# A change to a kernel

A Trainium2 kernel in raw Bass. Each change is traced through the code before it is run; then its result is given, and at the end why.

## The inputs

From the reference program:

~~~python
kernel_name = 'mk_hybrid_d1_jaxref_r8_079c1e'
~~~

The reference program's inputs, by name, type and shape:

~~~text
L0_attn_a_x: float32 [16, 512, 128]
L0_attn_a_norm_w: float32 [128]
L0_attn_a_in_proj_w: float32 [512, 128]
L0_attn_a_conv_w: float32 [256, 4]
L0_attn_a_conv_b: float32 [256]
L0_attn_a_x_proj_w: float32 [40, 256]
L0_attn_a_dt_w: float32 [256, 8]
L0_attn_a_dt_b: float32 [256]
L0_attn_a_A_log: float32 [256, 16]
L0_attn_a_Dp: float32 [256]
L0_attn_a_out_proj_w: float32 [128, 256]
L0_attn_a_ff_w1: float32 [128, 128]
L0_attn_a_ff_b1: float32 [128]
L0_attn_a_ff_w2: float32 [128, 128]
L0_attn_a_ff_b2: float32 [128]
L0_attn_a_ff_ln_w: float32 [128]
L0_attn_a_ff_ln_b: float32 [128]
L0_attn_b_W_in: float32 [128, 128]
L0_attn_b_b_in: float32 [128]
L0_attn_b_B_mat: float32 [128, 16]
L0_attn_b_C_mat: float32 [16, 128]
L0_attn_b_W_B: float32 [128, 128]
L0_attn_b_b_B: float32 [128]
L0_attn_b_W_D: float32 [128, 128]
L0_attn_b_b_D: float32 [128]
L0_attn_b_W_out: float32 [128, 128]
L0_attn_b_b_out: float32 [128]
L0_attn_b_W_ig: float32 [128, 16]
L0_attn_b_b_ig: float32 [16]
L0_attn_b_W_fg: float32 [128, 16]
L0_attn_b_b_fg: float32 [16]
L0_attn_b_gamma: float32 [128]
L0_attn_b_beta: float32 [128]
L0_ffn_w_q: float32 [128, 1024]
L0_ffn_keys: float32 [8, 32, 2, 64]
L0_ffn_w_down: float32 [8192, 128]
L0_ffn_w_up: float32 [8192, 128]
~~~

## The kernel

This version passes the check below. Parts that the changes do not touch are left out, as marked.

~~~python
from contextlib import ExitStack
import concourse.bass as bass
from concourse import mybir
ALU = mybir.AluOpType
ACT = mybir.ActivationFunctionType
F32 = mybir.dt.float32
BF16 = mybir.dt.bfloat16
I32 = mybir.dt.int32
U32 = mybir.dt.uint32
AX_X = mybir.AxisListType.X
P = 128
NB, T = 16, 512
NT = T // P
DI = 256
NH = DI // P
NS = 16
NK = 4
DR = 8
HEADS, KEYS, DK = 8, 32, 64
GR = 2 * HEADS
SIM = GR * KEYS
EPS = 1e-5
EXP_AND_LN = "natural_log_exp_and_others"
GELU_AND_TANH = "gelu_and_others"
SILU = "silu_and_others"
SIGMOID = "sigmoid_and_others"
BC = 2 * NS
PART = (0, 64, 96)
DT0 = 32
IG, FG, BX = 0, 32, 64
NDA = 4
NBC = 3
NP = 4
NCR = 1
BUFFER = [n % NP for n in range(NS)]
HALF = NT // 2
SPREAD = [(0, 0)] + [x for n in range(NS) for x in ((0, n + 1), (1, n)) if x[1] < NS]
LEAD = 3
PRE, CORE, POST = "pre", "core", "post"
OFFSET = {PRE: 1, CORE: 0, POST: -1}
DEPTH = 4
LAST_ITERATION = NB - 1 + DEPTH
LOOP_FROM, LOOP_TO = 5, 15
TURN = 4 * NS
SLOTS = {
    "pe_turn_x": (PRE, (5,)),
    "pe_conv": (PRE, (14, 18, 21, 26)),
    "pe_xproj": (PRE, (32,)),
# ... lines 49 to 128 left out
LAST_SLOTS = {
# ... lines 130 to 188 left out
POOL_STATES = (1, 9, 11)
DVE_STATES = tuple(n for n in range(NS) if n not in POOL_STATES)
def offset(phase, slot):
    return OFFSET[phase] - slot // TURN
def due(stage, i, q, slot):
    phase, slots = SLOTS[stage]
    last = isinstance(i, int) and i >= NB and stage in LAST_SLOTS
    for k, own in enumerate(slots):
        new = LAST_SLOTS[stage][1][k] if last else own
        both = last and i == NB and new // TURN < own // TURN
        for x in (own, new) if both else (new,):
            o = offset(phase, x)
            assert -DEPTH <= o <= OFFSET[phase] and new // TURN <= own // TURN
            if x % TURN == slot and (not isinstance(i, int) or 0 <= i + o < NB):
                yield i + o, (q + o) % 2, k
def at(b, per, k=0):
    return b * per + (k + 1)
def later(b):
    return not (isinstance(b, int) and b == 0)
def second(b):
    return not (isinstance(b, int) and b < 2)
def phases(i):
    return {p for p, o in OFFSET.items() if p != POST and 0 <= i + o < NB}
def run_pipeline(eng, iteration):
    iteration(-1, 1, phases(-1))
    for i in range(LOOP_FROM):
        iteration(i, i % 2, phases(i))
    every = {PRE, CORE}
    with eng.Fori(LOOP_FROM, LOOP_TO - 1, 2) as i:
        iteration(i, LOOP_FROM % 2, every)
        iteration(i + 1, 1 - LOOP_FROM % 2, every)
    for i in range(LOOP_TO, LAST_ITERATION + 1):
        iteration(i, i % 2, phases(i))
def build(nc, A):
    with ExitStack() as ctx:
        def sb(name, shape, dt=F32):
            return ctx.enter_context(nc.sbuf_tensor(name, shape, dt))
        def sem(name):
            return ctx.enter_context(nc.semaphore(name))
        ident = sb("ident", [P, P])
        pick = sb("pick", [P, BC], BF16)
        w_taps = sb("w_taps", [P, NK, DI])
        w_res = sb("w_res", [P, DI])
        w_xproj = sb("w_xproj", [P, NH, P])
        w_dt = sb("w_dt", [P, DI])
        w_out = sb("w_out", [P, NH, P])
        w_ff1 = sb("w_ff1", [P, P])
        w_ff2 = sb("w_ff2", [P, P])
        w_xp = sb("w_xp", [P, P])
        w_gate = sb("w_gate", [P, P])
        w_c = sb("w_c", [P, P])
        w_d = sb("w_d", [P, P])
        w_y = sb("w_y", [P, P])
        w_sim = sb("w_sim", [P, SIM])
# ... lines 243 to 247 left out
        decay = sb("decay", [P, NH, NS])
        norm_w = sb("norm_w", [P, 1])
        conv_b = sb("conv_b", [P, NH])
        dt_b = sb("dt_b", [P, NH])
        d_skip = sb("d_skip", [P, NH])
        b_ff1 = sb("b_ff1", [P, 1])
        b_ff2 = sb("b_ff2", [P, 1])
        b_xp = sb("b_xp", [P, 1])
        b_y = sb("b_y", [P, 1])
        b_xpy = sb("b_xpy", [P, 1])
        b_d = sb("b_d", [P, 1])
        b_gate = sb("b_gate", [P, 1])
        b_wb = sb("b_wb", [P, 1])
        b_bx = sb("b_bx", [P, 1])
        b_mat = sb("b_mat", [P, NS])
        eps = sb("eps", [P, 1])
# ... lines 264 to 267 left out
        xrT = sb("xrT", [P, NK - 1 + T])
        ucs = [sb(f"ucs{q}", [P, 2 * NH, T]) for q in range(2)]
        dbl = sb("dbl", [P, T])
        split = [sb(f"split{q}", [P, T], BF16) for q in range(2)]
# ... lines 272 to 276 left out
        dA = sb("dA", [P, NDA, NH, T])
# ... lines 278 to 289 left out
        xpT, gates = (sb(n, [P, T]) for n in ("xpT", "gates"))
# ... lines 291 to 327 left out
        bcast = [ctx.enter_context(nc.psum_tensor(f"bcast{k}", [P, 1, T], F32)) for k in range(NBC)]
        ysum = ctx.enter_context(nc.psum_tensor("ysum", [P, NH, T], F32))
        bank = [ctx.enter_context(nc.psum_tensor(f"bank{k}", [P, T], F32)) for k in range(3)]
        weights_in = sem("weights_in")
        cleared = sem("cleared")
        made = sem("made")
        folded = sem("folded")
        x_loaded = sem("x_loaded")
# ... lines 336 to 339 left out
        p_scale = sem("p_scale")
# ... lines 341 to 410 left out
        wq_t = tmp1[0:DK, 0:GR * P].rearrange("c (g d) -> c g d", g=GR)
        key_t = tmp2[0:DK, 0:SIM].rearrange("c (g k) -> c g k", g=GR)
        in_t = tmp2[:, 512:1024]
        wb_t = tmp2[:, 1024:1024 + P]
        taps = tmp3[:, 0:NK * DI].rearrange("p (k d) -> p k d", k=NK)
        rank_i = e1.rows[:, 3, 0:2, :].rearrange("p a b -> p (a b)").bitcast(I32)
        def everywhere(row):
            return row.partition_broadcast(P)
        loads = [
            (in_t, A["in_proj_t"]), (wq_t, A["wq_t"]), (key_t, A["key_t"]), (wb_t, A["wb_t"]),
            (taps.rearrange("p k d -> p (k d)"), everywhere(A["taps"])),
            (ln_w[:], everywhere(A["ln_w"])), (ln_b[:], everywhere(A["ln_b"])),
            (gamma[:], everywhere(A["gamma"])), (beta[:], everywhere(A["beta"])),
            (w_out[:], A["out_t"]), (w_ff1[:], A["ff1_t"]),
            (w_ff2[:], A["ff2_t"]), (w_xp[:], A["W_in"]),
            (w_d[:], A["W_D"]),
            (w_y[:], A["W_out"]), (decay[:], A["A_log"]), (norm_w[:], A["norm_w"]),
            (conv_b[:], A["conv_b"]), (dt_b[:], A["dt_b"]), (d_skip[:], A["Dp"]), (b_ff1[:], A["b1"]),
            (b_ff2[:], A["b2"]), (b_xp[:], A["b_in"]), (b_y[:], A["b_out"]), (b_d[:], A["b_D"]),
            (b_wb[:], A["b_B"]), (b_mat[:], A["B_mat"]),
        ]
        padded_loads = [
            (w_xproj[:, :, DT0:DT0 + DR], A["xproj_t"][:, :, 0:DR]), (w_dt[DT0:DT0 + DR, :], A["dt_w_t"]),
            (w_gate[:, IG:IG + NS], A["W_ig"]), (w_gate[:, FG:FG + NS], A["W_fg"]),
            (w_c[IG:IG + NS, :], A["C_mat"]), (b_gate[IG:IG + NS, :], A["b_ig"]),
            (b_gate[FG:FG + NS, :], A["b_fg"]),
        ] + [(w_xproj[:, :, r:r + BC], A["xproj_t"][:, :, DR:DR + BC]) for r in PART]
        LOADS = len(loads) + len(padded_loads)
        with nc.Block() as setup:
            @setup.sync
            def _(sp):
                sp.dma_start(x_in[:], A["x"][0]).then_inc(x_loaded, 16)
                for dst, src in loads[0::2]:
                    sp.dma_start(dst, src).then_inc(weights_in, 16)
                sp.wait_ge(cleared, 1)
                for dst, src in padded_loads[0::2]:
                    sp.dma_start(dst, src).then_inc(weights_in, 16)
            @setup.gpsimd
            def _(pool):
                pool.memset(ident[:], 0.0).then_inc(made, 1)
                pool.wait_ge(made, 1)
                pool.affine_select(out=ident[:], in_=ident[:], compare_op=ALU.not_equal, fill=1.0, base=0,
                                   pattern=[[-1, P]], channel_multiplier=1).then_inc(made, 1)
                pool.iota(rank_i, pattern=[[0, GR], [-1, KEYS]], base=KEYS, channel_multiplier=0).then_inc(made, 1)
            @setup.vector
            def _(dve):
                for tile in (w_xproj, w_dt, w_gate, w_c, b_gate, gates, dA, xrT, split[0], split[1], dbl):
                    nc.vector.memset(tile[:], 0.0)
                nc.vector.memset(eps[:], EPS).then_inc(cleared, 1)
                dve.wait_ge(made, 3)
                nc.vector.tensor_copy(rank_rev[:], rank_i)
                dve.wait_ge(cleared, 1)
                nc.vector.tensor_tensor(pick[:], ident[:, 0:BC], ident[:, PART[1]:PART[1] + BC],
                                        ALU.add).then_inc(cleared, 1)
                dve.wait_ge(cleared, 2)
                nc.vector.tensor_tensor(pick[:], pick[:], ident[:, PART[2]:PART[2] + BC], ALU.add)
                dve.wait_ge(weights_in, 16 * LOADS)
                nc.vector.tensor_scalar(in_t, in_t, norm_w[:, 0:1], None, ALU.mult).then_inc(cleared, 1)
                dve.wait_ge(cleared, 3)
                nc.vector.tensor_copy(w_res[:], in_t[:, DI:2 * DI])
                for k in range(NK):
                    nc.vector.tensor_tensor(w_taps[:, k, :], in_t[:, 0:DI], taps[:, k, :], ALU.mult)
                nc.vector.tensor_tensor(b_xpy[:], b_xp[:], b_y[:], ALU.add)
                dve.wait_ge(folded, 1)
                nc.vector.tensor_copy(w_sim[:], bank[0][:])
                nc.vector.tensor_copy(w_gate[:, BX:BX + NS], bank[1][:, 0:NS])
                nc.vector.tensor_copy(b_bx[0:NS, :], bank[1][0:NS, NS:NS + 1]).then_inc(cleared, 1)
                dve.wait_ge(folded, 2)
                nc.vector.tensor_tensor(b_ff1[:], b_ff1[:], bank[2][:, 0:1], ALU.subtract)
                nc.vector.tensor_tensor(b_d[:], b_d[:], bank[2][:, 1:2], ALU.subtract)
                nc.vector.tensor_tensor(b_gate[0:FG + NS, :], b_gate[0:FG + NS, :], bank[2][0:FG + NS, 2:3], ALU.subtract)
                nc.vector.tensor_tensor(b_bx[0:NS, :], b_bx[0:NS, :], bank[2][BX:BX + NS, 2:3],
                                        ALU.subtract).then_inc(cleared, 1)
            @setup.scalar
            def _(act):
                for dst, src in loads[1::2]:
                    act.dma_start(dst, src).then_inc(weights_in, 16)
                act.wait_ge(cleared, 1)
                for dst, src in padded_loads[1::2]:
                    act.dma_start(dst, src).then_inc(weights_in, 16)
                act.wait_ge(weights_in, 16 * LOADS)
                nc.scalar.activation(decay[:], decay[:], ACT.Exp).then_inc(p_scale, 1)
                act.wait_ge(p_scale, 1)
                nc.scalar.mul(decay[:], decay[:], -1.0).then_inc(p_scale, 1)
            @setup.tensor
            def _(pe):
                pe.wait_ge(weights_in, 16 * LOADS)
                for g in range(GR):
                    nc.tensor.matmul(bank[0][:, g * KEYS:(g + 1) * KEYS], wq_t[:, g, :], key_t[:, g, :],
                                     start=True, stop=True, skip_group_check=True)
                nc.tensor.matmul(bank[1][:, 0:NS], wb_t, b_mat[:], start=True, stop=True, skip_group_check=True)
                nc.tensor.matmul(bank[1][0:NS, NS:NS + 1], b_mat[:], b_wb[:], start=True, stop=True,
                                 skip_group_check=True).then_inc(folded, 1)
                nc.tensor.matmul(bank[2][:, 0:1], w_ff1[:], b_ff2[:], start=True, stop=True, skip_group_check=True)
                nc.tensor.matmul(bank[2][:, 1:2], w_d[:], b_y[:], start=True, stop=True, skip_group_check=True)
                pe.wait_ge(cleared, 4)
                nc.tensor.matmul(bank[2][:, 2:3], w_gate[:], b_y[:], start=True, stop=True,
                                 skip_group_check=True).then_inc(folded, 1)
        P_SCALE0 = 2
        def multiplied(c, n):
            if n in POOL_STATES:
                return pool_read, at(c, len(POOL_STATES), POOL_STATES.index(n))
            return read_out, at(c, len(DVE_STATES), DVE_STATES.index(n))
        def spread_used(c, k):
            w, n = SPREAD[k]
            if w == 0:
                return fed, at(c, NS, n)
            if n in POOL_STATES:
                return c_kept, at(c, len(POOL_STATES), POOL_STATES.index(n))
            return multiplied(c, n)
        block = ctx.enter_context(nc.Block())
        @block.sync
        def _(sp):
            def iteration(i, q, has):
                b = {p: i + o for p, o in OFFSET.items()}
                if PRE in has:
                    n = b[PRE]
                    if later(n):
                        sp.wait_ge(p_normed, at(n - 1, 1))
                        sp.wait_ge(p_kept, at(n - 1, 1))
                    if later(n):
                        sp.dma_start(x_in[:], A["x"][n]).then_inc(x_loaded, 16)
                for slot in range(TURN):
                    for m, r, _ in due("sp_xres", i, q, slot):
                        if later(m):
                            sp.wait_ge(x1_done, at(m - 1, 1))
                        sp.dma_start(x_res[:].rearrange("p (a d) -> p a d", a=NT),
                                     A["x"][m]).then_inc(xres_loaded, 16)
                    for m, r, _ in due("sp_store", i, q, slot):
                        sp.wait_ge(e2.added, at(m, 2, 1))
                        sp.dma_start(A["y"][m], x3[r][:]).then_inc(stored, 16)
            run_pipeline(sp, iteration)
            sp.wait_ge(stored, 16 * NB)
        @block.tensor
        def _(pe):
            busy, half_done = {}, set()
            def claim(k, i):
                assert k not in half_done
                if k in busy:
                    s, per, nth, off = busy[k]
                    pe.wait_ge(s, at(i + off, per, nth))
            def fill(k, i, m, stage, step, s, per, nth=0):
                phase, slots = SLOTS[stage]
                busy[k] = (s, per, nth, m - i if isinstance(i, int) else offset(phase, slots[step]))
            def turn(k, src, s):
                for t in range(NT):
                    mm = nc.tensor.transpose(bank[k][:, t * P:(t + 1) * P], src[:, t, :], ident[:])
                mm.then_inc(s, 1)
            def experts_sim(e, k, i, m, stage, t):
                claim(k, i)
                if t == 0:
                    pe.wait_ge(e.turned_sb, at(m, 1))
                nc.tensor.matmul(bank[k][:], e.xnT[:, t * P:(t + 1) * P], w_sim[:], start=True,
                                 stop=True).then_inc(e.sim, 1)
                fill(k, i, m, stage, t, e.masked, NT, t)
            def experts_sum(e, k, i, m, stage, half, residual):
# ... lines 567 to 571 left out
                else:
                    pe.wait_ge(e.added, at(m, 2, 0))
                nc.tensor.matmul(total, ident[:], residual[:, tiles, :], start=True, stop=False,
                                 skip_group_check=True)
                pe.wait_ge(e.scaled, at(m, NT, (half + 1) * HALF - 1))
                for h in range(HEADS):
                    mm = nc.tensor.matmul(total, ident[:], e.rows[:, tiles, h, P:2 * P], start=False,
                                          stop=(h == HEADS - 1), skip_group_check=True)
                mm.then_inc(e.summed, 1)
                if half == 1:
                    half_done.remove(k)
                    fill(k, i, m, stage, half, e.added, 2, 1)
            def iteration(i, q, has):
                for k in busy:
                    s, per, nth, off = busy[k]
                    busy[k] = (s, per, nth, off - 1)
                b = {p: i + o for p, o in OFFSET.items()}
                def spread(c, part, k):
                    w, n = SPREAD[k]
                    if k == 0:
                        pe.wait_ge(split_done, at(c, 1))
                    if k >= NBC:
                        pe.wait_ge(*spread_used(c, k - NBC))
                    elif later(c):
                        pe.wait_ge(*spread_used(c - 1, max(x for x in range(2 * NS) if x % NBC == k)))
                    r = w * NS + n
                    nc.tensor.matmul(bcast[k % NBC][:, 0, :], pick[:, r:r + 1].to_broadcast([P, P]), part[:],
                                     start=True, stop=True).then_inc((b_spread, c_spread)[w], 1)
                for slot in range(TURN):
                    n, part = divmod(slot, TURN // NS)
# ... lines 602 to 621 left out
                    for m, r, _ in due("pe_turn_x", i, q, slot):
                        claim(0, i)
                        pe.wait_ge(p_normed, at(m, 1))
                        turn(0, xr, p_turned)
                        fill(0, i, m, "pe_turn_x", 0, p_turned_sb, 1)
                    for m, r, k in due("pe_conv", i, q, slot):
                        claim(0, i)
                        if k == 0:
                            pe.wait_ge(p_turned_sb, at(m, 1))
                        if k < NH:
                            for tap in range(NK):
                                mm = nc.tensor.matmul(bank[0][:], w_taps[:, tap, k * P:(k + 1) * P],
# ... lines 634 to 639 left out
                    for m, r, _ in due("pe_xproj", i, q, slot):
                        claim(0, i)
                        pe.wait_ge(silu_done, at(m, 1))
                        for j in range(NH):
                            mm = nc.tensor.matmul(bank[0][:], w_xproj[:, j, :], ucs[r][:, j, :],
# ... lines 645 to 647 left out
                    for m, r, k in due("pe_dt", i, q, slot):
                        claim(0, i)
                        if k == 0:
                            pe.wait_ge(dbl_sb, at(m, 1))
                        nc.tensor.matmul(bank[0][:], w_dt[:, k * P:(k + 1) * P], dbl[:], start=True,
                                         stop=True).then_inc(dt_mm, 1)
                        fill(0, i, m, "pe_dt", k, dt_sb, NH, k)
                    for m, r, _ in due("pe_turn_e2", i, q, slot):
                        claim(0, i)
                        pe.wait_ge(e2.normed, at(m, 1))
                        turn(0, e2.xn, e2.turned)
                        fill(0, i, m, "pe_turn_e2", 0, e2.turned_sb, 1)
                    if PRE in has and slot == TURN - 1:
                        for k in range(1, NBC):
                            spread(b[PRE], split[1 - q], k)
                    for m, r, _ in due("pe_out", i, q, slot):
                        claim(1, i)
                        pe.wait_ge(y_gated, at(m, 1))
                        pe.wait_ge(p_kept, at(m, 1))
                        for j in range(NH):
                            nc.tensor.matmul(bank[1][:], w_out[:, j, :], ucs[r][:, j, :], start=(j == 0),
# ... lines 669 to 735 left out
        def _(act):
            table = [None]
            def needs(name):
                if table[0] != name:
                    act.preload_act_table_set(name)
                    table[0] = name
            def inverse_root(var, ln, out, logged, ln_at, done):
                nc.scalar.activation(ln[:], var, ACT.Ln, bias=eps[:, 0:1]).then_inc(logged, 1)
                act.wait_ge(logged, ln_at)
                nc.scalar.activation(out[:], ln[:], ACT.Exp, scale=-0.5).then_inc(done, 1)
            def normalise(dst, src, scale, offset, s):
                for t in range(NT):
                    op = nc.scalar.activation(dst[:, t, :], src[:, t, :], ACT.Identity, scale=scale[:, t:t + 1],
                                              bias=offset[:, t:t + 1])
                op.then_inc(s, 1)
            def tokens(k):
                return bank[k][:].rearrange("p (t d) -> p t d", t=NT)
            def experts_rstd(e, m):
                needs(EXP_AND_LN)
                act.wait_ge(e.stats, at(m, 2, 1))
                inverse_root(e.mv[:, :, 1], e.ln, e.rs, e.logged, at(m, 1), e.rstd)
            def experts_turned(e, k, m):
                act.wait_ge(e.turned, at(m, 1))
                nc.scalar.activation(e.xnT[:], bank[k][:], ACT.Copy).then_inc(e.turned_sb, 1)
            def experts_gelu(e, m, half):
                tiles = slice(half * HALF, (half + 1) * HALF)
                needs(GELU_AND_TANH)
                act.wait_ge(e.dotted, at(m, NT, (half + 1) * HALF - 1))
                nc.scalar.activation(e.act[:, tiles, :], e.dot[:, tiles, :], ACT.Gelu).then_inc(e.gelu, 1)
            def experts_out(e, k, dst, m, half):
                tiles = slice(half * HALF, (half + 1) * HALF)
                act.wait_ge(e.summed, at(m, 2, half))
                nc.scalar.activation(dst[:, tiles, :], tokens(k)[:, tiles, :], ACT.Copy).then_inc(e.added, 1)
            def experts_scale(e, m, t):
                if t % HALF == 0:
                    act.wait_ge(e.weighed, at(m, 2, t // HALF))
                for h in range(HEADS):
                    row = e.rows[:, t, h, P:2 * P]
                    op = nc.scalar.activation(row, row, ACT.Copy, scale=e.coef[:, t, h:h + 1])
                op.then_inc(e.scaled, 1)
            def iteration(i, q, has):
                b = {p: i + o for p, o in OFFSET.items()}
                def decays_of(n):
                    c = b[CORE]
                    needs(EXP_AND_LN)
                    if n == 0:
                        act.wait_ge(delta_done, at(c, 1))
                    if n >= NDA:
                        act.wait_ge(scanned, at(c, NS, n - NDA))
                    elif later(c):
                        act.wait_ge(scanned, at(c - 1, NS, NS + n - NDA))
                    for j in range(NH):
                        op = nc.scalar.activation(dA[:, n % NDA, j, 1:T], delta[q][:, j, 1:T], ACT.Exp,
                                                  scale=decay[:, j, n:n + 1])
                    op.then_inc(decays, 1)
                for slot in range(TURN):
                    n, part = divmod(slot, TURN // NS)
                    if CORE in has and part == 0:
                        for k in range(LEAD + 1) if n == 0 else [n + LEAD] if n + LEAD < NS else []:
                            decays_of(k)
                        if n in POOL_STATES:
# ... lines 797 to 800 left out
                            elif later(c):
                                act.wait_ge(pool_read, at(c - 1, len(POOL_STATES), len(POOL_STATES) + k - NCR))
                            nc.scalar.activation(c_row[:, k % NCR, :], bcast[SPREAD.index((1, n)) % NBC][:, 0, :],
                                                 ACT.Copy).then_inc(c_kept, 1)
# ... lines 805 to 809 left out
                        needs(EXP_AND_LN)
                        act.wait_ge(p_square, at(m, 2, 1))
                        inverse_root(m20[:], ln0, rr0, p_logged, at(m, 2, 1), p_rstd)
                    for m, r, _ in due("act_out", i, q, slot):
                        act.wait_ge(a_out, at(m, 1))
                        if later(m):
                            act.wait_ge(x1_done, at(m - 1, 1))
                        nc.scalar.activation(outT[:], bank[1][:], ACT.Identity,
                                             bias=b_ff2[:, 0:1]).then_inc(a_out_sb, 1)
                    for m, r, _ in due("act_tanh", i, q, slot):
                        needs(GELU_AND_TANH)
                        act.wait_ge(b_y_mm, at(m, 1))
                        nc.scalar.activation(xnbT[:], bank[2][:], ACT.Tanh, bias=b_d[:, 0:1]).then_inc(b_y_sb, 1)
                    for m, r, k in due("act_gelu_e1", i, q, slot):
                        experts_gelu(e1, m, k)
# ... lines 825 to 934 left out
        def _(dve):
            def statistics(src, st, mv, s, base):
                for t in range(NT):
                    op = nc.vector.bn_stats(st[:, t, :], src[:, t, :])
                op.then_inc(s, 1)
                dve.wait_ge(s, base)
                nc.vector.memset(idle_dve[:], 0.0)
                for t in range(NT):
                    op = nc.vector.bn_aggr(mv[:, t, :], st[:, t, :])
                op.then_inc(s, 1)
            def tokens(k):
                return bank[k][:].rearrange("p (t d) -> p t d", t=NT)
            def negative_mean(out, mv, scale, s):
                nc.vector.scalar_tensor_tensor(out=out[:], in0=mv[:, :, 0], scalar=-1.0, in1=scale[:],
                                               op0=ALU.mult, op1=ALU.mult).then_inc(s, 1)
            def normalise(dst, src, mv, scale, s):
                for t in range(NT):
                    op = nc.vector.tensor_scalar(dst[:, t, :], src[:, t, :], mv[:, t, 0:1], scale[:, t:t + 1],
                                                 ALU.subtract, ALU.mult)
                op.then_inc(s, 1)
# ... lines 955 to 988 left out
            def experts_dot(e, n, t):
                dve.wait_ge(e.fetched[t], (n + 1) * (16 * HEADS))
                for h in range(HEADS):
                    row = e.rows[:, t, h, 0:P]
                    op = nc.vector.tensor_tensor_reduce(row, row, e.xn[:, t, :], 1.0, 0.0, ALU.mult, ALU.add,
                                                        e.dot[:, t, h:h + 1])
                op.then_inc(e.dotted, 1)
            def experts_weigh(e, n, half):
                tiles = slice(half * HALF, (half + 1) * HALF)
                dve.wait_ge(e.gelu, at(n, 2, half))
                nc.vector.scalar_tensor_tensor(out=e.coef[:, tiles, :], in0=e.score[:, tiles, :], scalar=0.0,
                                               in1=e.act[:, tiles, :], op0=ALU.max,
                                               op1=ALU.mult).then_inc(e.weighed, 1)
            def iteration(i, q, has):
                b = {p: i + o for p, o in OFFSET.items()}
                def spread_tile(w, n):
                    return bcast[SPREAD.index((w, n)) % NBC][:].to_broadcast([P, NH, T])
                def feed(c, src, n):
                    if n == 0:
                        dve.wait_ge(du_done, at(c, 1))
                    dve.wait_ge(b_spread, at(c, NS, n))
                    before = [k for k in range(n) if BUFFER[k] == BUFFER[n]]
                    if before:
                        dve.wait_ge(y_sum, at(c, NS, before[-1]))
                    elif later(c):
                        dve.wait_ge(y_sum, at(c - 1, NS, max(k for k in range(NS) if BUFFER[k] == BUFFER[n])))
                    nc.vector.tensor_tensor(hp[:, BUFFER[n], :, :], src[:], spread_tile(0, n),
                                            ALU.mult).then_inc(fed, 1)
                for slot in range(TURN):
                    n, part = divmod(slot, TURN // NS)
                    if CORE in has and part == 0:
# ... lines 1020 to 1023 left out
                        nc.vector.tensor_tensor_scan(flat, dA[:, n % NDA, :, :].rearrange("p a b -> p (a b)"), flat,
                                                     0.0, ALU.mult, ALU.add).then_inc(scanned, 1)
                    if CORE in has and part == 1 and n + 1 < NS:
                        feed(b[CORE], du[q], n + 1)
                    if CORE in has and part == 2 and n in DVE_STATES:
# ... lines 1029 to 1031 left out
                        dve.wait_ge(scanned, at(c, NS, n))
                        nc.vector.tensor_tensor(state, state, spread_tile(1, n), ALU.mult).then_inc(read_out, 1)
                    for m, r, _ in due("dve_norm_x", i, q, slot):
                        dve.wait_ge(p_rstd, at(m, 2, 1))
                        nc.vector.tensor_tensor(s20[:], rs0[:], rr0[:], ALU.mult).then_inc(p_scale, 1)
                        dve.wait_ge(p_scale, P_SCALE0 + at(m, 1))
                        if later(m):
                            dve.wait_ge(p_turned, at(m - 1, 1))
                        normalise(xr, x_in, mv0, s20, p_normed)
                    for m, r, t in due("dve_dot_e1", i, q, slot):
                        experts_dot(e1, m, t)
                    for m, r, t in due("dve_dot_e2", i, q, slot):
                        experts_dot(e2, m, t)
# ... lines 1045 to 1097 left out
                    for m, r, _ in due("dve_scan_b", i, q, slot):
                        dve.wait_ge(b_gate_sb, at(m, 1))
                        nc.vector.scalar_tensor_tensor(out=gates[IG:IG + NS, :], in0=bank[2][BX:BX + NS, :],
                                                       scalar=b_bx[0:NS, 0:1], in1=gates[IG:IG + NS, :],
                                                       op0=ALU.add, op1=ALU.mult).then_inc(b_fed, 1)
                        dve.wait_ge(b_fed, at(m, 1))
                        nc.vector.tensor_tensor_scan(gates[IG:IG + NS, :], gates[FG:FG + NS, :], gates[IG:IG + NS, :],
                                                     0.0, ALU.mult, ALU.add).then_inc(b_scanned, 1)
                    for m, r, k in due("dve_weigh_e2", i, q, slot):
                        experts_weigh(e2, m, k)
                if PRE in has:
                    feed(b[PRE], du[1 - q], 0)
                if CORE in has:
                    c = b[CORE]
                    dve.wait_ge(y_sum, at(c, NS, NS - 1))
                    nc.vector.tensor_tensor(ucs[q][:, 0:NH, :], ysum[:], ucs[q][:, NH:2 * NH, :],
                                            ALU.mult).then_inc(y_gated, 1)
            run_pipeline(dve, iteration)
        @block.gpsimd
        def _(pool):
            def fetch(e, n, t):
                if t % HALF == 0:
                    pool.wait_ge(e.indexed, at(n, 2, t // HALF))
                    if later(n):
                        pool.wait_ge(e.summed, at(n - 1, 2, t // HALF))
                    pool.sem_inc(e.opened, 1)
                for h in range(HEADS):
                    pool.indirect_dma_start(
                        e.rows[:, t, h, :], None, A["experts"],
                        bass.IndirectOffsetOnAxis(ap=e.index[:, t, h:h + 1], axis=0)).then_inc(e.fetched[t], 16)
            def affine(rows, scale, shift, s, n):
                pool.tensor_tensor(rows, rows, scale[:].unsqueeze(1).to_broadcast([P, NT, P]),
                                   ALU.mult).then_inc(s, 1)
                pool.wait_ge(s, at(n, 2, 0))
                pool.tensor_tensor(rows, rows, shift[:].unsqueeze(1).to_broadcast([P, NT, P]),
                                   ALU.add).then_inc(s, 1)
                pool.wait_ge(s, at(n, 2, 1))
            def iteration(i, q, has):
                b = {p: i + o for p, o in OFFSET.items()}
                for slot in range(TURN):
                    n, part = divmod(slot, TURN // NS)
                    if CORE in has and part == 0 and n in POOL_STATES:
                        c, k = b[CORE], POOL_STATES.index(n)
                        pool.wait_ge(scanned, at(c, NS, n))
                        pool.wait_ge(c_kept, at(c, len(POOL_STATES), k))
                        state = hp[:, BUFFER[n], :, :]
                        pool.tensor_tensor(state, state,
                                           c_row[:, k % NCR, :].unsqueeze(1).to_broadcast([P, NH, T]),
                                           ALU.mult).then_inc(pool_read, 1)
                    for m, r, _ in due("pool_x1", i, q, slot):
                        z = outT[:].rearrange("p (t d) -> p t d", t=NT)
                        pool.wait_ge(xres_loaded, (m + 1) * 16)
                        pool.wait_ge(a_normed, at(m, 1))
                        affine(z, ln_w, ln_b, a_affine, m)
                        if second(m):
                            pool.wait_ge(e1.added, at(m - 2, 2, 1))
                        pool.tensor_tensor(x1[r][:], z, x_res[:].rearrange("p (t d) -> p t d", t=NT),
                                           ALU.add).then_inc(x1_done, 1)
                    for m, r, _ in due("pool_x3", i, q, slot):
                        pool.wait_ge(c_normed, at(m, 1))
                        affine(xnb[:], gamma, beta, b_affine, m)
                        if second(m):
                            pool.wait_ge(stored, (m - 1) * 16)
                        pool.tensor_tensor(x3[r][:], xnb[:], x2[:], ALU.add).then_inc(x3_done, 1)
                    for m, r, _ in due("pool_rest", i, q, slot):
                        if later(m):
                            pool.wait_ge(delta_done, at(m - 1, 1))
                        pool.wait_ge(dbl_sb, at(m, 1))
                        pool.tensor_tensor(rest, dbl[:], split[r][:], ALU.subtract).then_inc(rest1, 1)
                        pool.wait_ge(part2, at(m, 1))
                        pool.tensor_tensor(rest, rest, split[r][:], ALU.subtract).then_inc(rest2, 1)
                    for m, r, _ in due("pool_delta", i, q, slot):
                        pool.wait_ge(dt_log, at(m, 1))
                        pool.tensor_tensor(delta[r][:], delta[r][:], soft[:], ALU.add).then_inc(delta_done, 1)
                        pool.wait_ge(delta_done, at(m, 1))
                        if second(m):
                            pool.wait_ge(fed, at(m - 2, NS, NS - 1))
                        pool.tensor_tensor(du[r][:], delta[r][:], ucs[r][:, 0:NH, :], ALU.mult).then_inc(du_done, 1)
                    for m, r, t in due("pool_fetch_e2", i, q, slot):
                        fetch(e2, m, t)
                    for m, r, t in due("pool_fetch_e1", i, q, slot):
                        fetch(e1, m, t)
            run_pipeline(pool, iteration)
def kernel(**inputs):
# ... lines 1182 to 1184 left out
    def a(name):
        return np.asarray(inputs["L0_attn_a_" + name])
    def b(name):
        return np.asarray(inputs["L0_attn_b_" + name])
    def f(name):
        return np.asarray(inputs["L0_ffn_" + name])
    def halves(v):
        return v.reshape(NH, P, -1).transpose(1, 0, 2)
# ... lines 1193 to 1218 left out
    tensors = {k: nc.dram_tensor("in_" + k, v.shape, mybir.dt.from_np(v.dtype), kind="ExternalInput").ap()
               for k, v in data.items()}
    tensors["x"] = tensors["x"].rearrange("b (t p) d -> b p t d", p=P)
    y = nc.dram_tensor("y", (NB, T, P), F32, kind="ExternalOutput").ap()
# ... lines 1223 to 1226 left out
~~~

## The check

Each version is built for the chip and then run in the instruction-level simulator with its race detector on. The run must end, and the outputs must be finite and agree with the reference within bounds. A version can fail by a data race, a semaphore race, a deadlock, NaN or inf, wrong values, a read of memory that it has not written, or a refusal by the build. The simulator fills memory that was never written with NaN and refuses most reads of bytes that still belong to an earlier tile.

## Change 1, to the kernel above

~~~diff
--- before.py
+++ after.py
@@ -42,6 +42,7 @@
 LAST_ITERATION = NB - 1 + DEPTH
 LOOP_FROM, LOOP_TO = 5, 15
 TURN = 4 * NS
+TAPS_SLOT = 7
 SLOTS = {
     "pe_turn_x": (PRE, (5,)),
     "pe_conv": (PRE, (14, 18, 21, 26)),
@@ -328,7 +329,10 @@
         bcast = [ctx.enter_context(nc.psum_tensor(f"bcast{k}", [P, 1, T], F32)) for k in range(NBC)]
         ysum = ctx.enter_context(nc.psum_tensor("ysum", [P, NH, T], F32))
         bank = [ctx.enter_context(nc.psum_tensor(f"bank{k}", [P, T], F32)) for k in range(3)]
+        first_in = sem("first_in")
         weights_in = sem("weights_in")
+        tapped = sem("tapped")
+        decay_made = sem("decay_made")
         cleared = sem("cleared")
         made = sem("made")
         folded = sem("folded")
@@ -416,34 +420,38 @@
         rank_i = e1.rows[:, 3, 0:2, :].rearrange("p a b -> p (a b)").bitcast(I32)
         def everywhere(row):
             return row.partition_broadcast(P)
+        first_loads = [
+            (in_t, A["in_proj_t"]), (taps.rearrange("p k d -> p (k d)"), everywhere(A["taps"])),
+            (norm_w[:], A["norm_w"]), (conv_b[:], A["conv_b"]), (dt_b[:], A["dt_b"]), (decay[:], A["A_log"]),
+        ]
+        first_padded = [
+            (w_xproj[:, :, DT0:DT0 + DR], A["xproj_t"][:, :, 0:DR]), (w_dt[DT0:DT0 + DR, :], A["dt_w_t"]),
+        ] + [(w_xproj[:, :, r:r + BC], A["xproj_t"][:, :, DR:DR + BC]) for r in PART]
         loads = [
-            (in_t, A["in_proj_t"]), (wq_t, A["wq_t"]), (key_t, A["key_t"]), (wb_t, A["wb_t"]),
-            (taps.rearrange("p k d -> p (k d)"), everywhere(A["taps"])),
+            (wq_t, A["wq_t"]), (key_t, A["key_t"]), (wb_t, A["wb_t"]), (d_skip[:], A["Dp"]),
             (ln_w[:], everywhere(A["ln_w"])), (ln_b[:], everywhere(A["ln_b"])),
             (gamma[:], everywhere(A["gamma"])), (beta[:], everywhere(A["beta"])),
             (w_out[:], A["out_t"]), (w_ff1[:], A["ff1_t"]),
             (w_ff2[:], A["ff2_t"]), (w_xp[:], A["W_in"]),
-            (w_d[:], A["W_D"]),
-            (w_y[:], A["W_out"]), (decay[:], A["A_log"]), (norm_w[:], A["norm_w"]),
-            (conv_b[:], A["conv_b"]), (dt_b[:], A["dt_b"]), (d_skip[:], A["Dp"]), (b_ff1[:], A["b1"]),
+            (w_d[:], A["W_D"]), (w_y[:], A["W_out"]), (b_ff1[:], A["b1"]),
             (b_ff2[:], A["b2"]), (b_xp[:], A["b_in"]), (b_y[:], A["b_out"]), (b_d[:], A["b_D"]),
             (b_wb[:], A["b_B"]), (b_mat[:], A["B_mat"]),
-        ]
-        padded_loads = [
-            (w_xproj[:, :, DT0:DT0 + DR], A["xproj_t"][:, :, 0:DR]), (w_dt[DT0:DT0 + DR, :], A["dt_w_t"]),
             (w_gate[:, IG:IG + NS], A["W_ig"]), (w_gate[:, FG:FG + NS], A["W_fg"]),
             (w_c[IG:IG + NS, :], A["C_mat"]), (b_gate[IG:IG + NS, :], A["b_ig"]),
             (b_gate[FG:FG + NS, :], A["b_fg"]),
-        ] + [(w_xproj[:, :, r:r + BC], A["xproj_t"][:, :, DR:DR + BC]) for r in PART]
-        LOADS = len(loads) + len(padded_loads)
+        ]
+        FIRST = len(first_loads) + len(first_padded)
+        LOADS = len(loads)
         with nc.Block() as setup:
             @setup.sync
             def _(sp):
                 sp.dma_start(x_in[:], A["x"][0]).then_inc(x_loaded, 16)
-                for dst, src in loads[0::2]:
-                    sp.dma_start(dst, src).then_inc(weights_in, 16)
+                for dst, src in first_loads[1::2]:
+                    sp.dma_start(dst, src).then_inc(first_in, 16)
                 sp.wait_ge(cleared, 1)
-                for dst, src in padded_loads[0::2]:
+                for dst, src in first_padded[1::2]:
+                    sp.dma_start(dst, src).then_inc(first_in, 16)
+                for dst, src in loads[1::2]:
                     sp.dma_start(dst, src).then_inc(weights_in, 16)
             @setup.gpsimd
             def _(pool):
@@ -454,9 +462,13 @@
                 pool.iota(rank_i, pattern=[[0, GR], [-1, KEYS]], base=KEYS, channel_multiplier=0).then_inc(made, 1)
             @setup.vector
             def _(dve):
-                for tile in (w_xproj, w_dt, w_gate, w_c, b_gate, gates, dA, xrT, split[0], split[1], dbl):
+                for tile in (w_xproj, w_dt, w_gate, w_c):
                     nc.vector.memset(tile[:], 0.0)
-                nc.vector.memset(eps[:], EPS).then_inc(cleared, 1)
+                nc.vector.memset(b_gate[:], 0.0).then_inc(cleared, 1)
+                for tile in (xrT, split[0], split[1], dbl, gates):
+                    nc.vector.memset(tile[:], 0.0)
+                nc.vector.memset(dA[:, :, :, 0:1], 0.0)
+                nc.vector.memset(eps[:], EPS)
                 dve.wait_ge(made, 3)
                 nc.vector.tensor_copy(rank_rev[:], rank_i)
                 dve.wait_ge(cleared, 1)
@@ -464,49 +476,15 @@
                                         ALU.add).then_inc(cleared, 1)
                 dve.wait_ge(cleared, 2)
                 nc.vector.tensor_tensor(pick[:], pick[:], ident[:, PART[2]:PART[2] + BC], ALU.add)
-                dve.wait_ge(weights_in, 16 * LOADS)
-                nc.vector.tensor_scalar(in_t, in_t, norm_w[:, 0:1], None, ALU.mult).then_inc(cleared, 1)
-                dve.wait_ge(cleared, 3)
-                nc.vector.tensor_copy(w_res[:], in_t[:, DI:2 * DI])
-                for k in range(NK):
-                    nc.vector.tensor_tensor(w_taps[:, k, :], in_t[:, 0:DI], taps[:, k, :], ALU.mult)
-                nc.vector.tensor_tensor(b_xpy[:], b_xp[:], b_y[:], ALU.add)
-                dve.wait_ge(folded, 1)
-                nc.vector.tensor_copy(w_sim[:], bank[0][:])
-                nc.vector.tensor_copy(w_gate[:, BX:BX + NS], bank[1][:, 0:NS])
-                nc.vector.tensor_copy(b_bx[0:NS, :], bank[1][0:NS, NS:NS + 1]).then_inc(cleared, 1)
-                dve.wait_ge(folded, 2)
-                nc.vector.tensor_tensor(b_ff1[:], b_ff1[:], bank[2][:, 0:1], ALU.subtract)
-                nc.vector.tensor_tensor(b_d[:], b_d[:], bank[2][:, 1:2], ALU.subtract)
-                nc.vector.tensor_tensor(b_gate[0:FG + NS, :], b_gate[0:FG + NS, :], bank[2][0:FG + NS, 2:3], ALU.subtract)
-                nc.vector.tensor_tensor(b_bx[0:NS, :], b_bx[0:NS, :], bank[2][BX:BX + NS, 2:3],
-                                        ALU.subtract).then_inc(cleared, 1)
             @setup.scalar
             def _(act):
-                for dst, src in loads[1::2]:
+                for dst, src in first_loads[0::2]:
+                    act.dma_start(dst, src).then_inc(first_in, 16)
+                act.wait_ge(cleared, 1)
+                for dst, src in first_padded[0::2]:
+                    act.dma_start(dst, src).then_inc(first_in, 16)
+                for dst, src in loads[0::2]:
                     act.dma_start(dst, src).then_inc(weights_in, 16)
-                act.wait_ge(cleared, 1)
-                for dst, src in padded_loads[1::2]:
-                    act.dma_start(dst, src).then_inc(weights_in, 16)
-                act.wait_ge(weights_in, 16 * LOADS)
-                nc.scalar.activation(decay[:], decay[:], ACT.Exp).then_inc(p_scale, 1)
-                act.wait_ge(p_scale, 1)
-                nc.scalar.mul(decay[:], decay[:], -1.0).then_inc(p_scale, 1)
-            @setup.tensor
-            def _(pe):
-                pe.wait_ge(weights_in, 16 * LOADS)
-                for g in range(GR):
-                    nc.tensor.matmul(bank[0][:, g * KEYS:(g + 1) * KEYS], wq_t[:, g, :], key_t[:, g, :],
-                                     start=True, stop=True, skip_group_check=True)
-                nc.tensor.matmul(bank[1][:, 0:NS], wb_t, b_mat[:], start=True, stop=True, skip_group_check=True)
-                nc.tensor.matmul(bank[1][0:NS, NS:NS + 1], b_mat[:], b_wb[:], start=True, stop=True,
-                                 skip_group_check=True).then_inc(folded, 1)
-                nc.tensor.matmul(bank[2][:, 0:1], w_ff1[:], b_ff2[:], start=True, stop=True, skip_group_check=True)
-                nc.tensor.matmul(bank[2][:, 1:2], w_d[:], b_y[:], start=True, stop=True, skip_group_check=True)
-                pe.wait_ge(cleared, 4)
-                nc.tensor.matmul(bank[2][:, 2:3], w_gate[:], b_y[:], start=True, stop=True,
-                                 skip_group_check=True).then_inc(folded, 1)
-        P_SCALE0 = 2
         def multiplied(c, n):
             if n in POOL_STATES:
                 return pool_read, at(c, len(POOL_STATES), POOL_STATES.index(n))
@@ -518,6 +496,7 @@
             if n in POOL_STATES:
                 return c_kept, at(c, len(POOL_STATES), POOL_STATES.index(n))
             return multiplied(c, n)
+        small = bank[2]
         block = ctx.enter_context(nc.Block())
         @block.sync
         def _(sp):
@@ -581,10 +560,25 @@
                 if half == 1:
                     half_done.remove(k)
                     fill(k, i, m, stage, half, e.added, 2, 1)
+            def fold_weights():
+                pe.wait_ge(weights_in, 16 * LOADS)
+                for g in range(GR):
+                    nc.tensor.matmul(bank[1][:, g * KEYS:(g + 1) * KEYS], wq_t[:, g, :], key_t[:, g, :],
+                                     start=True, stop=True, skip_group_check=True)
+                nc.tensor.matmul(small[:, 8:8 + NS], wb_t, b_mat[:], start=True, stop=True, skip_group_check=True)
+                nc.tensor.matmul(small[0:NS, 8 + NS:9 + NS], b_mat[:], b_wb[:], start=True, stop=True,
+                                 skip_group_check=True).then_inc(folded, 1)
+                nc.tensor.matmul(small[:, 0:1], w_ff1[:], b_ff2[:], start=True, stop=True, skip_group_check=True)
+                nc.tensor.matmul(small[:, 1:2], w_d[:], b_y[:], start=True, stop=True, skip_group_check=True)
+                pe.wait_ge(cleared, 3)
+                nc.tensor.matmul(small[:, 2:3], w_gate[:], b_y[:], start=True, stop=True,
+                                 skip_group_check=True).then_inc(folded, 1)
             def iteration(i, q, has):
                 for k in busy:
                     s, per, nth, off = busy[k]
                     busy[k] = (s, per, nth, off - 1)
+                if isinstance(i, int) and i == 0:
+                    pe.wait_ge(cleared, 4)
                 b = {p: i + o for p, o in OFFSET.items()}
                 def spread(c, part, k):
                     w, n = SPREAD[k]
@@ -627,6 +621,7 @@
                     for m, r, k in due("pe_conv", i, q, slot):
                         claim(0, i)
                         if k == 0:
+                            pe.wait_ge(tapped, 2)
                             pe.wait_ge(p_turned_sb, at(m, 1))
                         if k < NH:
                             for tap in range(NK):
@@ -660,6 +655,8 @@
                     if PRE in has and slot == TURN - 1:
                         for k in range(1, NBC):
                             spread(b[PRE], split[1 - q], k)
+                    if isinstance(i, int) and i == -1 and slot == TURN - 1:
+                        fold_weights()
                     for m, r, _ in due("pe_out", i, q, slot):
                         claim(1, i)
                         pe.wait_ge(y_gated, at(m, 1))
@@ -774,11 +771,14 @@
                     op = nc.scalar.activation(row, row, ACT.Copy, scale=e.coef[:, t, h:h + 1])
                 op.then_inc(e.scaled, 1)
             def iteration(i, q, has):
+                if isinstance(i, int) and i == 0:
+                    act.wait_ge(cleared, 4)
                 b = {p: i + o for p, o in OFFSET.items()}
                 def decays_of(n):
                     c = b[CORE]
                     needs(EXP_AND_LN)
                     if n == 0:
+                        act.wait_ge(decay_made, 2)
                         act.wait_ge(delta_done, at(c, 1))
                     if n >= NDA:
                         act.wait_ge(scanned, at(c, NS, n - NDA))
@@ -810,6 +810,12 @@
                         needs(EXP_AND_LN)
                         act.wait_ge(p_square, at(m, 2, 1))
                         inverse_root(m20[:], ln0, rr0, p_logged, at(m, 2, 1), p_rstd)
+                    if isinstance(i, int) and i == -1 and slot == TURN - 1:
+                        needs(EXP_AND_LN)
+                        act.wait_ge(first_in, 16 * FIRST)
+                        nc.scalar.activation(decay[:], decay[:], ACT.Exp).then_inc(decay_made, 1)
+                        act.wait_ge(decay_made, 1)
+                        nc.scalar.mul(decay[:], decay[:], -1.0).then_inc(decay_made, 1)
                     for m, r, _ in due("act_out", i, q, slot):
                         act.wait_ge(a_out, at(m, 1))
                         if later(m):
@@ -999,6 +1005,27 @@
                 nc.vector.scalar_tensor_tensor(out=e.coef[:, tiles, :], in0=e.score[:, tiles, :], scalar=0.0,
                                                in1=e.act[:, tiles, :], op0=ALU.max,
                                                op1=ALU.mult).then_inc(e.weighed, 1)
+            def scale_taps():
+                dve.wait_ge(first_in, 16 * FIRST)
+                nc.vector.tensor_scalar(in_t, in_t, norm_w[:, 0:1], None, ALU.mult).then_inc(tapped, 1)
+                dve.wait_ge(tapped, 1)
+                nc.vector.tensor_copy(w_res[:], in_t[:, DI:2 * DI])
+                for k in range(NK):
+                    op = nc.vector.tensor_tensor(w_taps[:, k, :], in_t[:, 0:DI], taps[:, k, :], ALU.mult)
+                op.then_inc(tapped, 1)
+            def fold_biases():
+                dve.wait_ge(weights_in, 16 * LOADS)
+                nc.vector.tensor_tensor(b_xpy[:], b_xp[:], b_y[:], ALU.add)
+                dve.wait_ge(folded, 1)
+                nc.vector.tensor_copy(w_sim[:], bank[1][:])
+                nc.vector.tensor_copy(w_gate[:, BX:BX + NS], small[:, 8:8 + NS])
+                nc.vector.tensor_copy(b_bx[0:NS, :], small[0:NS, 8 + NS:9 + NS]).then_inc(cleared, 1)
+                dve.wait_ge(folded, 2)
+                nc.vector.tensor_tensor(b_ff1[:], b_ff1[:], small[:, 0:1], ALU.subtract)
+                nc.vector.tensor_tensor(b_d[:], b_d[:], small[:, 1:2], ALU.subtract)
+                nc.vector.tensor_tensor(b_gate[0:FG + NS, :], b_gate[0:FG + NS, :], small[0:FG + NS, 2:3], ALU.subtract)
+                nc.vector.tensor_tensor(b_bx[0:NS, :], b_bx[0:NS, :], small[BX:BX + NS, 2:3],
+                                        ALU.subtract).then_inc(cleared, 1)
             def iteration(i, q, has):
                 b = {p: i + o for p, o in OFFSET.items()}
                 def spread_tile(w, n):
@@ -1034,10 +1061,12 @@
                     for m, r, _ in due("dve_norm_x", i, q, slot):
                         dve.wait_ge(p_rstd, at(m, 2, 1))
                         nc.vector.tensor_tensor(s20[:], rs0[:], rr0[:], ALU.mult).then_inc(p_scale, 1)
-                        dve.wait_ge(p_scale, P_SCALE0 + at(m, 1))
+                        dve.wait_ge(p_scale, at(m, 1))
                         if later(m):
                             dve.wait_ge(p_turned, at(m - 1, 1))
                         normalise(xr, x_in, mv0, s20, p_normed)
+                    if isinstance(i, int) and i == -1 and slot == TAPS_SLOT:
+                        scale_taps()
                     for m, r, t in due("dve_dot_e1", i, q, slot):
                         experts_dot(e1, m, t)
                     for m, r, t in due("dve_dot_e2", i, q, slot):
@@ -1105,6 +1134,8 @@
                                                      0.0, ALU.mult, ALU.add).then_inc(b_scanned, 1)
                     for m, r, k in due("dve_weigh_e2", i, q, slot):
                         experts_weigh(e2, m, k)
+                if isinstance(i, int) and i == -1:
+                    fold_biases()
                 if PRE in has:
                     feed(b[PRE], du[1 - q], 0)
                 if CORE in has:
@@ -1133,6 +1164,8 @@
                                    ALU.add).then_inc(s, 1)
                 pool.wait_ge(s, at(n, 2, 1))
             def iteration(i, q, has):
+                if isinstance(i, int) and i == 0:
+                    pool.wait_ge(cleared, 4)
                 b = {p: i + o for p, o in OFFSET.items()}
                 for slot in range(TURN):
                     n, part = divmod(slot, TURN // NS)
~~~

### Trace

1. The diff, hunk by hunk.
   - `TAPS_SLOT = 7`; new semaphores `first_in`, `tapped`, `decay_made`.
   - The loads are split into `first_loads`/`first_padded` (on `first_in`) and `loads` (on `weights_in`), issued from sync and scalar.
   - Setup vector: the first `cleared` increment moves to the `b_gate` memset, and `dA` is zeroed only in column 0.
   - Setup arithmetic and all setup matmuls are removed; `P_SCALE0` goes.
   - `small = bank[2]` is added.
   - PE gains `fold_weights` (`bank[1]`, `small`) at iteration -1, slot 63, a `tapped` wait at `pe_conv` and a `cleared` wait at iteration 0.
   - ACT makes `decay` at iteration -1, slot 63. DVE gains `scale_taps` (slot 7) and `fold_biases` (end of iteration -1).
   - ACT and Pool wait for `cleared >= 4` at iteration 0.

2. Load counts. `first_loads` has 6 entries and `first_padded` has 2 + 3 = 5, so `FIRST` = 11 and the wait is for 176. Slices `[0::2]` and `[1::2]` cover 3 + 3 and 3 + 2. `loads` is likewise covered by both halves, and its wait is for the full total, so no partial count is trusted. The Trainium skill's DMA page says that only the full increment means the data has landed, and these waits ask for the full sums.

3. Are padded loads ordered behind the memsets? Sync and scalar wait `cleared >= 1` before `first_padded` and `loads`. The increment sits on the memset of `b_gate`, after those of `w_xproj`, `w_dt`, `w_gate` and `w_c` on the same queue. Every padded destination is among these five, so the order holds.

4. The `cleared` values: `b_gate` memset 1, first `pick` add 2, the `b_bx` copy in `fold_biases` 3, its last subtract 4. All come from DVE. PE waits for 3 before the `w_gate` matmul, and PE, ACT and Pool wait for 4 at iteration 0. The numbers agree with the removed chain minus the one `in_t` increment, which went to `tapped`.

5. Does the shorter `dA` memset leave unwritten bytes? `decays_of` writes `dA[:, n % NDA, j, 1:T]` for both `j`; the scan reads 0 to T. Column 0 of all four buffers and both halves is covered by `dA[:, :, :, 0:1]`. Closed.

6. First-stage weights. `pe_conv` with `k == 0` waits `tapped >= 2`, placed on the last `w_taps` multiply, after the `w_res` copy. `scale_taps` waits for all 176 of `first_in`. PE therefore reaches `pe_xproj` and `pe_dt` after `w_xproj` and `w_dt` landed; ACT's use of `conv_b` and `dt_b` on their results inherits that order if it waits for those matmuls, whose ACT lines are left out. `decay` waits `first_in` itself, then `decay_made` 1 and 2.

7. `p_scale`: ACT no longer adds 2, and the wait is `at(m, 1)`, so for m = 0 it is 1, which the `s20` multiply on the line before gives. No printed increment of `p_scale` by ACT remains.

8. Deadlock? PE at slot 63 of iteration -1 first spreads k = 1 and 2, which need no release for c = 0, then waits `weights_in`. DVE waits `folded` after its own slot 63. PE waits `cleared` 3, which DVE gives before it waits `folded` 2. DVE's `feed(b[PRE], ...)` follows. Pool at iteration -1 has no wait on `cleared` 4. In `scale_taps` at slot 7 DVE waits only for DMAs, which depend on a setup memset. No cycle appears.

9. Scratch lifetime: `wq_t`, `key_t` and `wb_t` lie in `tmp1` and `tmp2` and now stay live until slot 63; `in_t` and `taps` until slot 7. Whether an early stage writes these buffers is in lines left out, so nothing is concluded. `in_t` (columns 512 up) and `key_t` (below 512) are disjoint.

10. PSUM in `fold_weights`. The removed code put the similarity weights in `bank[0]`, the `W_B` products in `bank[1]` and the bias columns in `bank[2]`. Now similarity goes to `bank[1]`, while products and bias columns share `small`:
    - PE writes `small[:, 8:24]`, then `small[0:NS, 24:25]` with `.then_inc(folded, 1)`.
    - With no wait, PE writes `small[:, 0:1]` and `small[:, 1:2]`.
    - DVE after `folded >= 1` copies `bank[1]`, then reads `small[:, 8:8 + NS]` and `small[0:NS, 8 + NS:9 + NS]`.

    Do the later `start=True` matmuls destroy columns 8 to 24? The Trainium skill's PSUM page says that the first-matmul flag clears written-bits, not data, so values survive and no add follows there.

11. Is PE's write of columns 0 and 1 ordered with DVE's read of columns 8 to 24? DVE's only gate is `folded >= 1`, which fires on the matmul before those two. PE's next wait, `cleared >= 3`, stands after them. So no semaphore orders the pair in either direction. The bytes differ, but both are in `bank[2]`, 2 KiB per partition, on all four quadrants. The PSUM page says that two engines on one bank and quadrant collide even at disjoint columns, and that guarding must be by bank and quadrant.

12. Does time hide it? DVE first copies 512 fp32 columns out of `bank[1]`, while the two matmuls have N = 1, so in practice PE probably finishes first. That is a likely order and not an enforced one. The kernel elsewhere guards exactly this: `experts_sum` for the second half waits `e.added` of the first half before writing other columns of the same bank. In the removed setup DVE's early reads hit banks 0 and 1 while PE wrote bank 2, so this conflict is new.

13. The third matmul, `small[:, 2:3]`, is guarded by `cleared >= 3`, set on the last of the DVE copies; the DVE reads of columns 0 to 2 wait `folded >= 2`. Those pairs close. PE's users of banks 1 and 2 from iteration 0 on come behind its `cleared >= 4` wait.

14. Weighing: load counts, semaphore values and deadlock close; scratch reuse is unseen. The unordered same-bank pair in step 11 exists on every schedule, although the simulated times may not overlap. The forecast is a data race in the form of a PSUM bank conflict, in `fold_weights` against `fold_biases`.

Verdict before the run: it fails with a data race (chance of passing: 20 in 100).

### Result

The version failed with a data race.

~~~text
PsumBankConflict: PSUM bank conflict (core 0): DVE READ(bank2) and the earlier PE WRITE(bank2) both use PSUM bank 7, partitions 0-31, and nothing orders them: the earlier instruction is PE instruction #41 and engine DVE is only synchronized with PE instructions through #39.
Prior Instruction I-298 :  PE Matmult out=[dt.float32@bank2_set+1:[[512, 128], [1, 1]]] in=[dt.float32@b_y_set:[[1, 128], [1, 1]], dt.float32@w_d_set:[[128, 128], [1, 128]]] start_tensor_calc=True stop_tensor_calc=True tile_size=(128, 128) tile_position=(0, 0) 
Current Instruction I-4936 : DVE TensorCopy out=[dt.float32@w_gate_set+64:[[128, 128], [1, 16]]] in=[dt.float32@bank2_set+8:[[512, 128], [1, 16]]] 
~~~

## Trying a fix

Step 11 found this fault. PE #41 is the `w_d` matmul into `small[:, 1:2]`; DVE I-4936 copies `small[:, 8:8 + NS]`. `folded` covers PE only through #39, the `b_wb` matmul. The first increment belongs on #41, ahead of the existing `cleared` wait.

~~~diff
--- before.py
+++ after.py
@@ -568,7 +568,8 @@
                 nc.tensor.matmul(small[:, 8:8 + NS], wb_t, b_mat[:], start=True, stop=True, skip_group_check=True)
                 nc.tensor.matmul(small[0:NS, 8 + NS:9 + NS], b_mat[:], b_wb[:], start=True, stop=True,
+                                 skip_group_check=True)
+                nc.tensor.matmul(small[:, 0:1], w_ff1[:], b_ff2[:], start=True, stop=True, skip_group_check=True)
+                nc.tensor.matmul(small[:, 1:2], w_d[:], b_y[:], start=True, stop=True,
                                  skip_group_check=True).then_inc(folded, 1)
-                nc.tensor.matmul(small[:, 0:1], w_ff1[:], b_ff2[:], start=True, stop=True, skip_group_check=True)
-                nc.tensor.matmul(small[:, 1:2], w_d[:], b_y[:], start=True, stop=True, skip_group_check=True)
                 pe.wait_ge(cleared, 3)
                 nc.tensor.matmul(small[:, 2:3], w_gate[:], b_y[:], start=True, stop=True,
~~~

With `folded` at 1 only after #41, every PE write before the `cleared >= 3` wait precedes the DVE reads, and the `small[:, 2:3]` matmul follows them. `folded` still totals 2 and no wait is added, so no cycle arises. The remaining risk is a fault hidden after I-4936, likely in scratch reuse or left-out users of the late weights; the `cleared >= 4` waits cover PE, ACT and Pool from iteration 0. Chance of passing: 84 in 100.

The patched version passed the check.

The run confirms that the first `folded` increment, placed on the `w_d` matmul, closes the conflict and that no second fault hid behind it in the simulator; the patched version was not run on a chip. It cures the fault and keeps the whole change. It gives up the overlap of the two one-column matmuls with DVE's `w_sim` copy from `bank[1]`. Issuing those two matmuls after `pe.wait_ge(cleared, 3)` is another place to mend.

## Why change 1 failed

The PSUM page of the Trainium skill decides the case: guarding goes by bank × quadrant, so each of the producer's writes there has to be ordered either before the reader's access or after it. The writes by the `w_ff1` and `w_d` matmuls had neither order against the DVE reads behind the first `folded` wait. Before the change, the reads behind the first `folded` wait touched `bank[0]` and `bank[1]`, while PE went on in `bank[2]`. The chip does not arbitrate: an overlap raises an error and can corrupt the read; harm there is possible but not run.

The trace in hindsight. The forecast of the trace was right, and step 11 decided it. Step 1 overstates with "Setup arithmetic and all setup matmuls are removed": the `rank_rev` copy and both `pick` adds stay in setup. Step 8's "DVE waits only for DMAs" at slot 7 omits `dve.wait_ge(tapped, 1)`, which DVE's own scaling satisfies; its conclusion stands. Step 12's parallel with `experts_sum` rests on partly left-out lines, and its timing is an estimate. The patched version keeps the scratch lifetimes left open in step 9, and the check found no fault there; on a chip that is not run.

To carry over. When results from several PSUM tensors are packed into one, check for each semaphore increment whether the producer writes that same bank again, in a quadrant that the consumer accesses, before a wait that covers the consumer's access: by the PSUM page, disjoint columns do not separate two engines, while different quadrants or banks do.
